# A change to a kernel

A Trainium2 kernel in Tile for eight cores. Each change is traced through the code before it is run; then its result is given, and at the end why.

## The inputs

From the reference program:

~~~python
kernel_name = 'mk_seq_preln_d2_jaxref_r4_ba83b3'
~~~

The reference program's inputs, by name, type and shape, before any split over the cores:

~~~text
L0_attn_x: bfloat16 [8, 512, 256]
L0_attn_Wq: bfloat16 [256, 256]
L0_attn_Aq: bfloat16 [256, 8]
L0_attn_Bq: bfloat16 [8, 256]
L0_attn_Wk: bfloat16 [256, 256]
L0_attn_Ak: bfloat16 [256, 8]
L0_attn_Bk: bfloat16 [8, 256]
L0_attn_Wv: bfloat16 [256, 256]
L0_attn_Av: bfloat16 [256, 8]
L0_attn_Bv: bfloat16 [8, 256]
L0_attn_Wp: bfloat16 [256, 256]
L0_ffn_gate_w: bfloat16 [8, 256]
L0_ffn_gate_bank: bfloat16 [8, 256, 512]
L0_ffn_up_bank: bfloat16 [8, 256, 512]
L0_ffn_down_bank: bfloat16 [8, 512, 256]
L1_attn_W_in: bfloat16 [3072, 256]
L1_attn_b_in: bfloat16 [3072]
L1_attn_W_out: bfloat16 [256, 1024]
L1_attn_b_out: bfloat16 [256]
L1_ffn_w_gate: bfloat16 [704, 256]
L1_ffn_w_up: bfloat16 [704, 256]
L1_ffn_w_down: bfloat16 [256, 704]
~~~

## The kernel

This version passes the check below.

~~~python
import numpy as np
from concourse import mybir
F32 = mybir.dt.float32
BF16 = mybir.dt.bfloat16
AF = mybir.ActivationFunctionType
ALU = mybir.AluOpType
AX = mybir.AxisListType
U16 = mybir.dt.uint16
T = 512
NT = 4
D = 256
GR = 128
Z_LO, Z_HI = 1e-25, 1e25
NE, NO = 8, 3
NSLOT = GR * (NE + NO)
ALL8 = ("core_a", "core_b", "hbm")
def input_shard_spec():
    return {
        "L0_attn_x": (ALL8, None, None),
        "L1_attn_W_in": (ALL8, None),
        "L1_attn_W_out": (None, ALL8),
        "L1_ffn_w_gate": (ALL8, None),
        "L1_ffn_w_up": (ALL8, None),
        "L1_ffn_w_down": (ALL8, None),
    }
def _bf16_split(v, n):
    import ml_dtypes
    parts, rest = [], np.asarray(v, np.float64)
    for _ in range(n):
        p = rest.astype(np.float32).astype(ml_dtypes.bfloat16)
        parts.append(p)
        rest = rest - p.astype(np.float64)
    return parts
def _consts():
    import ml_dtypes
    bf = ml_dtypes.bfloat16
    start = 2.0 ** (-(2.0 ** (-(np.log2(16) - 3))))
    slopes = np.array([start * start**i for i in range(16)])
    kaug = np.zeros((128, 4, T), bf)
    qaug = np.zeros((128, 1), np.float32)
    j = np.arange(T)
    for h in range(16):
        g, p = divmod(h, 4)
        parts = _bf16_split(-slopes[h] * j, 3)
        for r in range(3):
            kaug[32 * p + 16 + r, g, :] = parts[r]
    for p in range(4):
        qaug[32 * p + 16 : 32 * p + 19, 0] = 1.0
    f = np.arange(32, dtype=np.float32) / 31.0
    theta = (10000.0**f).astype(np.float32)
    pos = np.arange(T, dtype=np.float32)[None, :] / theta[:, None]
    cos = np.tile(np.cos(pos), (4, 1)).astype(bf)
    sn = np.sin(pos)
    sin = np.concatenate([sn, -sn, sn, -sn], 0).astype(bf)
    ident = np.eye(128).astype(bf)
    mask = (np.arange(128)[None, :] >= np.arange(128)[:, None]).astype(bf)
    tri = (np.arange(128)[None, :] > np.arange(128)[:, None]).astype(bf)
    identf = np.eye(128).astype(np.float32)
    mneg = np.where(np.arange(128)[None, :] > np.arange(128)[:, None], -1e30, 0.0).astype(bf)
    iota = np.tile(np.arange(GR * NE, dtype=np.uint16)[None, :], (128, 1))
    pidx = (np.arange(128)[:, None] + 128 * np.arange(NE)[None, :]).astype(np.float32)
    low = np.zeros((8, 8), np.float32)
    low[np.arange(8)[:, None] > np.arange(8)[None, :]] = 1.0
    sml = np.zeros((128, 88), np.float32)
    sml[:, 0:8] = np.arange(8, 0, -1)
    sml[:, 8:16] = GR * np.arange(8)
    sml[:, 16:80] = low.reshape(1, 64)
    sml[:, 80:88] = np.arange(8)
    cbf = np.concatenate([ident, mask, tri, mneg], 1)
    cs = np.concatenate([cos, sin], 1)
    cf = np.concatenate([qaug, pidx, sml, np.full((128, 4), -0.5, np.float32)], 1)
    return dict(cbf=cbf, cs=cs, cf=cf, identf=identf, iota=iota, kaug=kaug)
def kernel(tc, ins, outs):
    nc = tc.nc
    C = {k: nc.inline_tensor(v, name="cst_" + k) for k, v in _consts().items()}
    with tc.sbuf_pool(name="flags", bufs=1) as FP:
        rcs = FP.tile([128, 2, NT, 16], F32, name="rcs")
        flags = FP.tile([1, 8, 16], BF16, name="flags")
        bad = FP.tile([1, 1], F32, name="bad")
        badi = FP.tile([1, 1], mybir.dt.int32, name="badi")
        _body(tc, ins, outs[0], C, (rcs, flags, FP))
        nc.vector.tensor_reduce(out=bad[:], in_=flags[:].rearrange("p r f -> p (r f)"), axis=AX.X, op=ALU.max)
        nc.vector.tensor_copy(out=badi[:], in_=bad[:])
        rv = nc.values_load(badi[0:1, 0:1], min_val=0, max_val=1)
        with tc.If(rv > 0):
            _body(tc, ins, outs[0], C, None)
def _body(tc, ins, out, C, guard):
    import contextlib
    from concourse import bass
    nc = tc.nc
    with contextlib.ExitStack() as es:
        P1 = es.enter_context(tc.sbuf_pool(name="p1", bufs=1))
        W2 = es.enter_context(tc.sbuf_pool(name="w2", bufs=2))
        W4 = es.enter_context(tc.sbuf_pool(name="w4", bufs=5))
        PB = es.enter_context(tc.psum_pool(name="pb", bufs=2))
        PS = es.enter_context(tc.psum_pool(name="ps", bufs=1))
        p0cm = tc.sbuf_pool(name="p0", bufs=1)
        P0 = p0cm.__enter__()
        def big(dt=F32, n=1024):
            return PB.tile([128, n], dt, name="pbig", tag="pbig")
        flip = [0]
        def small(shape=(128, 512), dt=F32, tag="C"):
            if tag == "C":
                flip[0] ^= 1
                tag = "C%d" % flip[0]
            return PS.tile(list(shape), dt, name="ps" + tag, tag=tag)
        def cload(name, shape, dt, eng, pool=P1):
            t = pool.tile(shape, dt, name="c_" + name)
            eng.dma_start(out=t[:], in_=C[name][:])
            return t
        def sync_dep(a, b):
            tc.add_manual_dep(a.ins, b.ins.name, mybir.DependencyInfo(mybir.DependencyClass.Sync, mybir.DependencyReason.DATA), reason="order")
        warm = P0.tile([128, 1], F32, name="warm")
        nc.gpsimd.memset(warm[:], 1.0)
        nc.gpsimd.tensor_tensor(out=warm[:], in0=warm[:], in1=warm[:], op=ALU.pow)
        cbf = P1.tile([128, 4, 128], BF16, name="cbf")
        nc.scalar.dma_start(out=cbf[:].rearrange("p a b -> p (a b)"), in_=C["cbf"][:])
        ident, mask, tri, mneg = (cbf[:, i, :] for i in range(4))
        xb = P0.tile([128, NT, D], BF16, name="xb")
        nc.sync.dma_start(out=xb[:], in_=ins["L0_attn_x"][0].rearrange("(t p) d -> p t d", p=128))
        wnat = {n: P0.tile([128, 2, D], BF16, name="wnat" + n) for n in "qkv"}
        anat = P0.tile([128, 3, 2, 8], BF16, name="anat")
        bnat = P0.tile([8, 3, D], BF16, name="bnat")
        def ldw(n, eng):
            eng.dma_start(out=wnat[n][:], in_=ins["L0_attn_W" + n][:, :].rearrange("(c p) d -> p c d", p=128))
        def lda(n, eng):
            eng.dma_start(out=anat[:, "qkv".index(n)], in_=ins["L0_attn_A" + n][:, :].rearrange("(c p) r -> p c r", p=128))
            eng.dma_start(out=bnat[:, "qkv".index(n)], in_=ins["L0_attn_B" + n][:, :])
        ldw("q", nc.scalar)
        lda("q", nc.sync)
        lda("k", nc.sync)
        ldw("k", nc.sync)
        lda("v", nc.scalar)
        ldw("v", nc.scalar)
        cf = P1.tile([128, 101], F32, name="cf")
        nc.sync.dma_start(out=cf[:], in_=C["cf"][:])
        qaug, pidx, sml, mhalf = cf[:, 0:1], cf[:, 1:9], cf[:, 9:97], cf[:, 97:101]
        kaug = cload("kaug", [128, 4, T], BF16, nc.sync, P0)
        wp = P0.tile([128, 2, D], BF16, name="wp")
        nc.sync.dma_start(out=wp[:], in_=ins["L0_attn_Wp"][:, :].rearrange("(c p) d -> p c d", p=128))
        gw = P0.tile([8, D], BF16, name="gw")
        nc.sync.dma_start(out=gw[:], in_=ins["L0_ffn_gate_w"][:, :])
        win_s = P0.tile([128, 3, D], BF16, name="win_s")
        nc.sync.dma_start(out=win_s[:], in_=ins["L1_attn_W_in"][:, :].rearrange("(c p) d -> p c d", p=128))
        wo_s = P0.tile([128, 2, 128], BF16, name="wo_s")
        nc.sync.dma_start(out=wo_s[:], in_=ins["L1_attn_W_out"][:, :].rearrange("(c p) d -> p c d", p=128))
        NF = 512 + 704
        fw = P0.tile([88, NF], BF16, name="fw")
        bqk = P1.tile([24, 128], BF16, name="bqk")
        bo = P1.tile([1, D], BF16, name="bo")
        cs = P1.tile([128, 2 * T], BF16, name="cs")
        bT = P1.tile([128, 16], F32, name="bT")
        bvT = P1.tile([128, 8], BF16, name="bvT")
        crow = P1.tile([1, D], BF16, name="crow")
        cosT, sinT = cs[:, 0:T], cs[:, T : 2 * T]
        ones = P1.tile([128, 128], BF16, name="ones")
        nc.vector.memset(ones[:], 1.0)
        gball = P1.tile([128, 8, 2, 512], BF16, name="gball", tag="m0")
        uball = P1.tile([128, 8, 2, 512], BF16, name="uball", tag="m1")
        dball = P1.tile([128, 8, 4, D], BF16, name="dball", tag="m2")
        x = P1.tile([128, NT, D], F32, name="x")
        def ln_tile(t, tag):
            st = W2.tile([128, 6], F32, name="st", tag="st" + tag)
            mv = W2.tile([128, 2], F32, name="mv", tag="mv" + tag)
            nc.vector.bn_stats(out=st[:], in_=x[:, t, :])
            nc.vector.bn_aggr(out=mv[:], in_=st[:])
            rs = W2.tile([128, 1], F32, name="rs", tag="rs" + tag)
            nc.vector.tensor_scalar_add(rs[:], mv[:, 1:2], 1e-5)
            rstd = W2.tile([128, 1], F32, name="rstd", tag="rstd" + tag)
            nc.gpsimd.tensor_tensor(out=rstd[:], in0=rs[:], in1=mhalf[:, 0:1], op=ALU.pow)
            return mv, rstd
        def normalize(dst, t, tag, src=None):
            mv, rstd = ln_tile(t, tag)
            return nc.vector.tensor_scalar(out=dst, in0=x[:, t, :] if src is None else src, scalar1=mv[:, 0:1], scalar2=rstd[:, 0:1], op0=ALU.subtract, op1=ALU.mult)
        def transposed(dst, src, eng, tag="C"):
            pt = small((128, 2, 128), BF16, tag)
            for c in range(2):
                nc.tensor.transpose(pt[:, c, :], src[:, c * 128 : c * 128 + 128], ident)
            if eng is nc.scalar:
                return nc.scalar.copy(out=dst, in_=pt[:])
            return eng.tensor_copy(out=dst, in_=pt[:])
        wqk = {n: P0.tile([128, 2, 16, 32], BF16, name="wT" + n) for n in "qk"}
        for n in "qk":
            nc.gpsimd.memset(wqk[n][:], 0.0)
        wvT = P0.tile([128, 2, D], BF16, name="wTv")
        xn = P0.tile([128, NT, D], BF16, name="xn", tag="xn")
        xT0 = P0.tile([128, 2, T], BF16, name="xT", tag="xT")
        st = P0.tile([128, NT, 6], F32, name="st0")
        mv = P0.tile([128, NT, 2], F32, name="mv0")
        rs = P0.tile([128, NT], F32, name="rs0")
        rstd = P0.tile([128, NT], F32, name="rstd0")
        for t in range(NT):
            nc.vector.bn_stats(out=st[:, t, :], in_=xb[:, t, :])
        for t in range(NT):
            nc.vector.bn_aggr(out=mv[:, t, :], in_=st[:, t, :])
        nc.vector.tensor_scalar_add(rs[:], mv[:, :, 1], 1e-5)
        nc.gpsimd.tensor_tensor(out=rstd[:], in0=rs[:], in1=mhalf, op=ALU.pow)
        va = P0.tile([128, NT, 16, 17], BF16, name="va")
        nc.gpsimd.memset(va[:], 1.0)
        aT = P0.tile([8, 3, D], BF16, name="aT")
        pa = small((8, 3, D), BF16)
        for n in range(3):
            for c in range(2):
                nc.tensor.transpose(pa[:, n, c * 128 : (c + 1) * 128], anat[:, n, c, :], ident)
        nc.vector.tensor_scalar_mul(aT[:], pa[:], 2.0)
        for ni, n in enumerate("qkv"):
            pw = small((128, 2, D), tag="AB"[ni] if ni < 2 else "C")
            for kc in range(2):
                for oc in range(2):
                    nc.tensor.matmul(pw[:, kc, oc * 128 : oc * 128 + 128], lhsT=wnat[n][:, oc, kc * 128 : kc * 128 + 128], rhs=ident, start=kc + oc == 0, stop=False)
            for kc in range(2):
                nc.tensor.matmul(pw[:, kc, :], lhsT=bnat[:, ni, kc * 128 : kc * 128 + 128], rhs=aT[:, ni, :], start=False, stop=kc == 1)
            if n == "v":
                nc.scalar.copy(out=wvT[:], in_=pw[:])
            else:
                for kc in range(2):
                    (nc.scalar.copy if kc else nc.vector.tensor_copy)(out=wqk[n][:, kc, :, 0:16], in_=pw[:, kc, :].rearrange("p (h e) -> p h e", e=16))
        for t in range(NT):
            nc.vector.tensor_scalar(out=xn[:, t, :], in0=xb[:, t, :], scalar1=mv[:, t, 0:1], scalar2=rstd[:, t : t + 1], op0=ALU.subtract, op1=ALU.mult)
            last = transposed(xT0[:, :, t * 128 : t * 128 + 128], xn[:, t, :], nc.scalar if t % 2 else nc.vector)
        def rcp(layer, t, h, n):
            if guard is None:
                return W2.tile([128, n], F32, name="rc%d" % n)[:]
            return guard[0][:, layer, t, h : h + n]
        NPAIR = (4, 2, 1, 1)
        def attn_tile(t, score, score_nat, pv, scale, mask_eng):
            w = (t + 1) * 128
            if guard is None:
                for pr in range(8):
                    for i in range(2):
                        ps = big()
                        score_nat(ps[:, 0:w], i, pr)
                        nc.tensor.matmul(ps[:, t * 128 : w], lhsT=ident, rhs=mneg, start=False, stop=True)
                        nm = W2.tile([128, 1], F32, name="nm")
                        nc.vector.tensor_reduce(out=nm[:], in_=ps[:, 0:w], axis=AX.X, op=ALU.max)
                        nc.vector.tensor_scalar_mul(nm[:], nm[:], -scale)
                        pn = W4.tile([128, 2, 512], BF16, name="pn", tag="pt")
                        nc.scalar.activation(out=pn[:, 0, 0:w], in_=ps[:, 0:w], func=AF.Exp, scale=scale, bias=nm[:, 0:1])
                        pT = small((128, 4, 128), BF16)
                        for kb in range(t + 1):
                            nc.tensor.transpose(pT[:, kb, :], pn[:, 0, kb * 128 : kb * 128 + 128], ident)
                        nc.vector.tensor_copy(out=pn[:, 1, 0:w], in_=pT[:, 0 : t + 1, :].rearrange("p k q -> p (k q)"))
                        pv(pr, i, [(kb, pn[:, 1, kb * 128 : kb * 128 + 128]) for kb in range(t + 1)])
                return
            for u in range(8 // NPAIR[t]):
                prs = range(u * NPAIR[t], (u + 1) * NPAIR[t])
                ps = big()
                for pi, pr in enumerate(prs):
                    for kb in range(t + 1):
                        for i in range(2):
                            o = i * 512 + pi * w + kb * 128
                            pm = mask_eng is None and kb == t
                            if pm:
                                nc.tensor.matmul(ps[:, o : o + 128], lhsT=mneg, rhs=ident, start=True, stop=False)
                            score(ps[:, o : o + 128], i, pr, kb, not pm)
                pt = W4.tile([128, 2, 512], BF16, name="pt", tag="pt")
                tot = NPAIR[t] * w
                nc.scalar.activation(out=pt[:, :, 0:tot], in_=ps[:].rearrange("p (i n) -> p i n", i=2)[:, :, 0:tot], func=AF.Exp, scale=scale)
                if mask_eng is not None:
                    dg = pt[:, :, 0:tot].rearrange("p i (a n) -> p i a n", n=w)[:, :, :, t * 128 : w]
                    mb = mask.unsqueeze(1).unsqueeze(1).broadcast_to([128, 2, NPAIR[t], 128])
                    mask_eng.tensor_tensor(out=dg, in0=dg, in1=mb, op=ALU.mult)
                for pi, pr in enumerate(prs):
                    for i in range(2):
                        pv(pr, i, [(kb, pt[:, i, pi * w + kb * 128 : pi * w + kb * 128 + 128]) for kb in range(t + 1)])
        qT = P0.tile([128, 4, T], BF16, name="qT")
        kT = P0.tile([128, 4, T], BF16, name="kT")
        for g in range(4):
            pq = small()
            for kc in range(2):
                nc.tensor.matmul(pq[:], lhsT=wqk["q"][:, kc, 4 * g : 4 * g + 4, :].rearrange("p h e -> p (h e)"), rhs=xT0[:, kc, :], start=kc == 0, stop=kc == 1)
            nc.scalar.activation(out=qT[:, g, :], in_=pq[:], func=AF.Identity, bias=qaug[:, 0:1], scale=0.25)
            pk = small()
            for kc in range(2):
                nc.tensor.matmul(pk[:], lhsT=wqk["k"][:, kc, 4 * g : 4 * g + 4, :].rearrange("p h e -> p (h e)"), rhs=xT0[:, kc, :], start=kc == 0, stop=kc == 1)
            nc.vector.tensor_tensor(out=kT[:, g, :], in0=pk[:], in1=kaug[:, g, :], op=ALU.add)
        for t in range(NT):
            pv_ = small((128, D))
            for kc in range(2):
                nc.tensor.matmul(pv_[:], lhsT=xT0[:, kc, t * 128 : t * 128 + 128], rhs=wvT[:, kc, :], start=kc == 0, stop=kc == 1)
            nc.vector.tensor_copy(out=va[:, t, :, 0:16], in_=pv_[:].rearrange("p (h e) -> p h e", e=16))
        wpT = P0.tile([128, 2, D], BF16, name="wpT")
        pp = small((128, 2, D), BF16)
        for g in range(2):
            for c in range(2):
                nc.tensor.transpose(pp[:, g, c * 128 : c * 128 + 128], wp[:, c, g * 128 : g * 128 + 128], ident)
        nc.scalar.copy(out=wpT[:], in_=pp[:])
        gwT = P1.tile([128, 2, 8], BF16, name="gwT")
        pg = small((128, 2, 8), BF16)
        for c in range(2):
            nc.tensor.transpose(pg[:, c, :], gw[:, c * 128 : c * 128 + 128], ident[0:8, 0:8])
        nc.vector.tensor_copy(out=gwT[:], in_=pg[:])
        nc.gpsimd.tensor_copy(out=x[:], in_=xb[:])
        nc.gpsimd.memset(fw[:, 512:1216], 1.0)
        def after(i_):
            sync_dep(i_, last)
        identf = P0.tile([128, 128], F32, name="identf")
        iota = P0.tile([128, GR * NE], U16, name="iota")
        after(nc.sync.dma_start(out=identf[:], in_=C["identf"][:]))
        after(nc.sync.dma_start(out=iota[:], in_=C["iota"][:]))
        for e in range(0, 8, 2):
            for d_, nm in ((gball, "gate"), (uball, "up"), (dball, "down")):
                after(nc.sync.dma_start(out=d_[:, e : e + 2], in_=ins["L0_ffn_%s_bank" % nm][e : e + 2].rearrange("e (c p) h -> p e c h", p=128)))
        after(nc.sync.dma_start(out=fw[:, 0:256], in_=ins["L1_ffn_w_gate"][:, :]))
        after(nc.sync.dma_start(out=fw[:, 256:512], in_=ins["L1_ffn_w_up"][:, :]))
        after(nc.sync.dma_start(out=fw[0:32, 512:1216], in_=ins["L1_ffn_w_down"][:, :]))
        after(nc.sync.dma_start(out=cs[:], in_=C["cs"][:]))
        after(nc.sync.dma_start(out=bqk[:], in_=ins["L1_attn_b_in"][:].rearrange("(c p) -> c p", p=128)))
        after(nc.sync.dma_start(out=bo[:], in_=ins["L1_attn_b_out"][:].unsqueeze(0)))
        pay_a = [P0.tile([128, 384], BF16, name="pay_a%d" % kc) for kc in range(2)]
        pay_o = P0.tile([128, D], BF16, name="pay_o")
        pay_g = P0.tile([128, 2, 2, 88], BF16, name="pay_g")
        pay_d = P0.tile([88, 8, 32], BF16, name="pay_d")
        ev_a = [P1.tile([128, 8, 384], BF16, name="ev_a%d" % kc) for kc in range(2)]
        ev_o = P1.tile([128, 8, D], BF16, name="ev_o")
        ev_g = P1.tile([128, 8, 2, 2, 88], BF16, name="ev_g")
        ev_d = P1.tile([88, 8, 8, 32], BF16, name="ev_d")
        def quant(dst, src, parts, ncol, pool, tag, meng, segs, gate):
            nb = ncol // 16
            blk = lambda a: a.rearrange("p (b e) -> p b e", e=16)
            sc = pool.tile([parts, nb], F32, name="qsc", tag=tag + "sc")
            sync_dep(nc.vector.tensor_reduce(out=sc[:], in_=blk(src), axis=AX.X, op=ALU.max, apply_absolute_value=True), gate)
            nc.vector.tensor_scalar(out=sc[:], in0=sc[:], scalar1=1.0 / 6.0, scalar2=1e-12, op0=ALU.mult, op1=ALU.max)
            ri = pool.tile([parts, nb], F32, name="qri", tag=tag + "ri")
            nc.vector.reciprocal(ri[:], sc[:])
            nc.vector.tensor_scalar(out=ri[:], in0=ri[:], scalar1=1.0 - 2.0**-22, scalar2=None, op0=ALU.mult)
            xs = pool.tile([parts, ncol], F32, name="qx", tag=tag + "x")
            meng.tensor_tensor(out=blk(xs[:]), in0=blk(src), in1=ri[:].unsqueeze(2).broadcast_to([parts, nb, 16]), op=ALU.mult)
            cc = pool.tile([parts, ncol], F32, name="qc", tag=tag + "c")
            nc.scalar.activation(out=cc[:], in_=xs[:], func=AF.Abs, scale=float(2**22))
            xr = pool.tile([parts, ncol], F32, name="qr", tag=tag + "r")
            nc.vector.scalar_tensor_tensor(out=xr[:], in0=cc[:], scalar=float(2**22), in1=xs[:], op0=ALU.max, op1=ALU.add)
            nc.vector.scalar_tensor_tensor(out=xs[:], in0=cc[:], scalar=float(2**22), in1=xr[:], op0=ALU.max, op1=ALU.subtract, reverse1=True)
            b0 = 0
            for n_ in segs:
                sb_ = slice(b0, b0 + n_)
                meng.tensor_tensor(out=dst[:, b0 * 16 : b0 * 16 + n_ * 16].rearrange("p (e b) -> p b e", b=n_), in0=blk(xs[:])[:, sb_], in1=sc[:, sb_].unsqueeze(2).broadcast_to([parts, n_, 16]), op=ALU.mult)
                b0 += n_
        def fquant(dst, src, nb, tag, meng):
            n = nb * 16
            eb = lambda a: a.rearrange("p (e b) -> p e b", b=nb)
            bc = lambda a: a.unsqueeze(1).broadcast_to([128, 16, nb])
            am = F3.tile([128, nb], F32, name="am", tag=tag + "am")
            nc.vector.tensor_reduce(out=am[:], in_=src.rearrange("p (e b) -> p b e", b=nb), axis=AX.X, op=ALU.max, apply_absolute_value=True)
            sc = F3.tile([128, nb], BF16, name="sc", tag=tag + "sc")
            nc.vector.tensor_scalar(out=sc[:], in0=am[:], scalar1=1.0 / 6.0, scalar2=1e-12, op0=ALU.mult, op1=ALU.max)
            ri = F3.tile([128, nb], BF16, name="ri", tag=tag + "ri")
            with nc.allow_low_precision("block scales in bf16"):
                nc.vector.reciprocal(ri[:], sc[:])
            xs = F3.tile([128, n], BF16, name="xs", tag=tag + "xs")
            nc.vector.tensor_tensor(out=eb(xs[:]), in0=eb(src), in1=bc(ri[:]), op=ALU.mult)
            cu = F3.tile([128, n], U16, name="cu", tag=tag + "cu")
            nc.vector.tensor_scalar(out=cu[:], in0=xs[:].bitcast(U16), scalar1=0x7F80, scalar2=0x0040, op0=ALU.bitwise_and, op1=ALU.bitwise_or)
            nc.vector.tensor_scalar(out=cu[:], in0=cu[:], scalar1=float(0x3FC0), scalar2=float(0x300), op0=ALU.max, op1=ALU.add)
            cb_ = cu[:].bitcast(BF16)
            nc.vector.tensor_tensor(out=xs[:], in0=xs[:], in1=cb_, op=ALU.add)
            nc.vector.tensor_tensor(out=xs[:], in0=xs[:], in1=cb_, op=ALU.subtract)
            meng.tensor_tensor(out=eb(dst), in0=eb(xs[:]), in1=bc(sc[:]), op=ALU.mult)
        def prep_attn_weights():
            for kc in range(2):
                pw = small((128, 384), BF16, "B")
                for c in range(3):
                    nc.tensor.transpose(pw[:, c * 128 : c * 128 + 128], win_s[:, c, kc * 128 : kc * 128 + 128], ident)
                nc.vector.tensor_copy(out=pay_a[kc][:], in_=pw[:])
            pw = small((128, D), BF16, "B")
            for c in range(2):
                nc.tensor.transpose(pw[:, c * 128 : c * 128 + 128], wo_s[:, c, :], ident)
            nc.vector.tensor_copy(out=pay_o[:], in_=pw[:])
            with tc.collective(replica_groups=[list(range(8))], shared_outs=[ev_a[0][:], ev_a[1][:], ev_o[:]], sems=1) as cc:
                (recv,) = cc.sems
                for dst, src in ((ev_a[0][:], pay_a[0][:]), (ev_a[1][:], pay_a[1][:]), (ev_o[:], pay_o[:])):
                    cc.remote_dma_broadcast_einops(dst, src, remote_sem=recv, repeat="R p f -> S p R f")
                cc.wait_inc(recv, 48, acquire=[ev_a[0][:], ev_a[1][:], ev_o[:]])
        def prep_ffn_weights(routed):
            fq = P0.tile([88, NF], BF16, name="fq")
            quant(fq[:], fw[:], 88, NF, P0, "wq", nc.gpsimd, (16, 16, 44), routed)
            pw = small((128, 4, 88), BF16, "B")
            for m in range(2):
                for kc in range(2):
                    nc.tensor.transpose(pw[:, 2 * m + kc, :], fq[:, m * 256 + kc * 128 : m * 256 + kc * 128 + 128], ident[0:88, 0:88])
            nc.vector.tensor_copy(out=pay_g[:].rearrange("p m c f -> p (m c) f"), in_=pw[:])
            pw = small((88, 8, 32), BF16, "B")
            for c in range(8):
                nc.tensor.transpose(pw[:, c, :], fq[0:32, 512 + c * 88 : 512 + c * 88 + 88], ident[0:32, 0:32])
            nc.vector.tensor_copy(out=pay_d[:], in_=pw[:])
            with tc.collective(replica_groups=[list(range(8))], shared_outs=[ev_g[:], ev_d[:]], sems=1) as cc:
                (recv,) = cc.sems
                fl = lambda t, s: t[:].rearrange(s)
                cc.remote_dma_broadcast_einops(fl(ev_g, "p r m c f -> p r (m c f)"), fl(pay_g, "p m c f -> p (m c f)"), remote_sem=recv, repeat="R p f -> S p R f")
                cc.remote_dma_broadcast_einops(fl(ev_d, "p r m c -> p r (m c)"), fl(pay_d, "p m c -> p (m c)"), remote_sem=recv, repeat="R p f -> S p R f")
                cc.wait_inc(recv, 32, acquire=[ev_g[:], ev_d[:]])
        xT1 = P0.tile([128, 2, T], BF16, name="xT1", tag="xT1")
        xn1 = P0.tile([128, NT, D], BF16, name="xn1", tag="xn1")
        pl = P0.tile([128, NT, 8], F32, name="lg")
        ots = []
        for t in range(NT):
            po = small((128, 16, 17), tag="A")
            def score(ap, i, pr, kb, first, t=t):
                g, p = pr % 4, 32 * (2 * (pr // 4) + i)
                nc.tensor.matmul(ap, lhsT=kT[p : p + 32, g, kb * 128 : kb * 128 + 128], rhs=qT[p : p + 32, g, t * 128 : t * 128 + 128], start=True, stop=True)
            def score_nat(ap, i, pr, t=t):
                g, p = pr % 4, 32 * (2 * (pr // 4) + i)
                nc.tensor.matmul(ap, lhsT=qT[p : p + 32, g, t * 128 : t * 128 + 128], rhs=kT[p : p + 32, g, 0 : (t + 1) * 128], start=True, stop=False)
            def pv(pr, i, blocks, po=po):
                h = 4 * (pr % 4) + 2 * (pr // 4) + i
                for kb, b in blocks:
                    nc.tensor.matmul(po[:, h, :], lhsT=b, rhs=va[:, kb, h, :], start=kb == 0, stop=kb == len(blocks) - 1)
            attn_tile(t, score, score_nat, pv, 1.0, nc.vector)
            rc = rcp(0, t, 0, 16)
            nc.vector.reciprocal(rc, po[:, :, 16])
            ot = W4.tile([128, D], BF16, name="ot", tag="ot0")
            ots.append(ot)
            nc.vector.tensor_tensor(out=ot[:].rearrange("p (h e) -> p h e", e=16), in0=po[:, :, 0:16], in1=rc.unsqueeze(2).broadcast_to([128, 16, 16]), op=ALU.mult)
        for t in range(NT):
            ot = ots[t]
            oT = W2.tile([128, 2, 128], BF16, name="oT")
            transposed(oT[:], ot[:], nc.vector)
            py = small((128, D))
            for c in range(2):
                nc.tensor.matmul(py[:], lhsT=oT[:, c, :], rhs=wpT[:, c, :], start=c == 0, stop=c == 1)
            nc.vector.tensor_tensor(out=x[:, t, :], in0=x[:, t, :], in1=py[:], op=ALU.add)
            normalize(xn1[:, t, :], t, "b")
            transposed(xT1[:, :, t * 128 : t * 128 + 128], xn1[:, t, :], nc.vector)
            pg = small((128, 8))
            for kc in range(2):
                nc.tensor.matmul(pg[:], lhsT=xT1[:, kc, t * 128 : t * 128 + 128], rhs=gwT[:, kc, :], start=kc == 0, stop=kc == 1)
            nc.vector.tensor_copy(out=pl[:, t, :], in_=pg[:])
        prep_attn_weights()
        b48 = lambda a: a.unsqueeze(2).broadcast_to([128, NT, 8])
        mx = P1.tile([128, NT], F32, name="mx")
        wt = P1.tile([128, NT, 8], F32, name="wt")
        oh = P1.tile([128, NT, 8], BF16, name="oh")
        nc.vector.tensor_reduce(out=mx[:], in_=pl[:], axis=AX.X, op=ALU.max)
        nc.vector.tensor_tensor(out=wt[:], in0=pl[:], in1=b48(mx[:]), op=ALU.is_ge)
        nc.vector.tensor_tensor(out=wt[:], in0=wt[:], in1=sml[:, 0:8].unsqueeze(1).broadcast_to([128, NT, 8]), op=ALU.mult)
        nc.vector.tensor_reduce(out=mx[:], in_=wt[:], axis=AX.X, op=ALU.max)
        nc.vector.tensor_tensor(out=oh[:], in0=wt[:], in1=b48(mx[:]), op=ALU.is_equal)
        pr_ = small((128, NT, 8))
        for t in range(NT):
            for j in range(t + 1):
                nc.tensor.matmul(pr_[:, t, :], lhsT=(tri if j == t else ones[:]), rhs=oh[:, j, :], start=j == 0, stop=j == t)
        pc = small((128, 8))
        for j in range(NT):
            nc.tensor.matmul(pc[:], lhsT=ones[:], rhs=oh[:, j, :], start=j == 0, stop=j == NT - 1)
        bt8 = lambda a: a.unsqueeze(1).broadcast_to([128, NT, 8])
        gm = P0.tile([128, NT, NSLOT], BF16, name="gm")
        xg = P0.tile([128, 2, NSLOT], BF16, name="xg")
        gt = P0.tile([128, NE + NO, T], BF16, name="gt")
        y = P0.tile([128, NE + NO, D], BF16, name="y")
        def select(sv):
            nc.vector.tensor_tensor(out=sv[:], in0=sv[:], in1=oh[:], op=ALU.mult)
            slot = P0.tile([128, NT], F32, name="slot%d" % len(slots))
            nc.vector.tensor_reduce(out=slot[:], in_=sv[:], axis=AX.X, op=ALU.add)
            slots.append(slot)
            return slot
        def gather(slot, i0, s0, n):
            for t in range(NT):
                last_ = nc.vector.tensor_scalar(out=gm[:, t, s0 : s0 + n], in0=iota[:, i0 : i0 + n], scalar1=slot[:, t : t + 1], scalar2=None, op0=ALU.is_equal)
            for kc in range(2):
                pgt = small((128, n))
                for t in range(NT):
                    nc.tensor.matmul(pgt[:], lhsT=xn1[:, t, kc * 128 : kc * 128 + 128], rhs=gm[:, t, s0 : s0 + n], start=t == 0, stop=t == NT - 1)
                nc.scalar.copy(out=xg[:, kc, s0 : s0 + n], in_=pgt[:])
            return last_
        def slot_rows(slot, i):
            psl = small()
            for t in range(NT):
                nc.tensor.matmul(psl[:, t * 128 : t * 128 + 128], lhsT=slot[:, t : t + 1].broadcast_to([128, 128]), rhs=identf[:], start=True, stop=True)
            srow = P0.tile([128, T], U16, name="srow%d" % i)
            nc.scalar.copy(out=srow[:], in_=psl[:])
            return srow
        slots = []
        sv = P0.tile([128, NT, 8], F32, name="sv")
        over = P0.tile([128, NT, 8], F32, name="over")
        nc.vector.tensor_scalar(out=over[:], in0=pr_[:], scalar1=float(GR), scalar2=4096.0, op0=ALU.is_ge, op1=ALU.mult)
        nc.vector.tensor_tensor(out=sv[:], in0=pr_[:], in1=bt8(sml[:, 8:16]), op=ALU.add)
        nc.vector.tensor_tensor(out=sv[:], in0=sv[:], in1=over[:], op=ALU.add)
        slot1 = select(sv)
        gather(slot1, 0, 0, 512)
        ntl = P0.tile([128, 8], F32, name="ntl")
        nc.vector.tensor_scalar(out=ntl[:], in0=pc[:], scalar1=1.0 / GR, scalar2=(GR - 1.0) / GR - 0.5 + 0.5 / GR, op0=ALU.mult, op1=ALU.add)
        rank = P0.tile([128, NT, 8], F32, name="rank")
        nc.vector.tensor_copy(out=rank[:], in_=pr_[:])
        routed = gather(slot1, 512, 512, 512)
        nc.vector.tensor_scalar(out=ntl[:], in0=ntl[:], scalar1=float(2**23), scalar2=-float(2**23), op0=ALU.add, op1=ALU.add)
        nc.vector.tensor_scalar(out=ntl[:], in0=ntl[:], scalar1=-1.0, scalar2=0.0, op0=ALU.add, op1=ALU.max)
        pre = P0.tile([128, 8, 8], F32, name="pre")
        nc.vector.tensor_tensor(out=pre[:], in0=ntl[:].unsqueeze(1).broadcast_to([128, 8, 8]), in1=sml[:, 16:80].rearrange("p (a b) -> p a b", a=8), op=ALU.mult)
        st8 = P0.tile([128, 8], F32, name="st8")
        nc.vector.tensor_reduce(out=st8[:], in_=pre[:], axis=AX.X, op=ALU.add)
        inc = P0.tile([1, 8], F32, name="inc")
        nc.vector.tensor_tensor(out=inc[:], in0=st8[0:1, :], in1=ntl[0:1, :], op=ALU.add)
        cmp_ = P0.tile([1, NO, 8], F32, name="cmp")
        nc.vector.tensor_tensor(out=cmp_[:], in0=inc[:].unsqueeze(1).broadcast_to([1, NO, 8]), in1=sml[0:1, 80 : 80 + NO].unsqueeze(2).broadcast_to([1, NO, 8]), op=ALU.is_le)
        eid = P0.tile([1, NO], F32, name="eid")
        nc.vector.tensor_reduce(out=eid[:], in_=cmp_[:], axis=AX.X, op=ALU.add)
        eidi = P0.tile([1, NO], mybir.dt.int32, name="eidi")
        nc.vector.tensor_scalar(out=eidi[:], in0=eid[:], scalar1=7.0, scalar2=1024.0, op0=ALU.min, op1=ALU.mult)
        nc.vector.tensor_scalar(out=st8[:], in0=st8[:], scalar1=float(GR), scalar2=float(-GR), op0=ALU.mult, op1=ALU.add)
        nc.vector.tensor_scalar(out=over[:], in0=over[:], scalar1=-1.0, scalar2=4096.0, op0=ALU.mult, op1=ALU.add)
        nc.vector.tensor_tensor(out=rank[:], in0=rank[:], in1=over[:], op=ALU.add)
        nc.vector.tensor_tensor(out=rank[:], in0=rank[:], in1=bt8(st8[:]), op=ALU.add)
        slot2 = select(rank)
        gather(slot2, 0, GR * NE, GR * NO)
        srow1 = slot_rows(slot1, 1)
        srow2 = slot_rows(slot2, 2)
        gbf = gball[:].rearrange("p e c h -> p (e c h)")
        ubf = uball[:].rearrange("p e c h -> p (e c h)")
        dbf = dball[:].rearrange("p e c h -> p (e c h)")
        pX = [small((128, 2, D)) for _ in range(2)]
        if flip[0]:
            pX.reverse()
        def scatter(j):
            for t in range(NT):
                nc.tensor.matmul(pX[t // 2][:, t % 2, :], lhsT=gt[:, j, t * 128 : t * 128 + 128], rhs=y[:, j, :], start=j == 0 and t % 2 == 0, stop=j == NE + NO - 1 and t % 2 == 1)
        for j in range(NE + NO):
            pa = big()
            if j < NE:
                for hc in range(4):
                    for m, wb in ((0, gball), (1, uball)):
                        o = m * 512 + hc * 128
                        for kc in range(2):
                            nc.tensor.matmul(pa[:, o : o + 128], lhsT=wb[:, j, kc, hc * 128 : hc * 128 + 128], rhs=xg[:, kc, j * GR : j * GR + GR], start=kc == 0, stop=kc == 1)
            else:
                off = nc.tensor.value_load(eidi[0:1, j - NE : j - NE + 1], min_val=0, max_val=7 * 1024)
                for m, wb in ((0, gbf), (1, ubf)):
                    for kc in range(2):
                        nc.tensor.matmul(pa[:, m * 512 : m * 512 + 512], lhsT=xg[:, kc, j * GR : j * GR + GR], rhs=wb[:, bass.ds(off + kc * 512, 512)], start=kc == 0, stop=kc == 1)
            sl = W2.tile([128, 512], BF16, name="sl")
            nc.scalar.activation(out=sl[:], in_=pa[:, 0:512], func=AF.Silu)
            hT = W2.tile([128, 4, 128], BF16, name="hT")
            hg = hT if j < NE else W2.tile([128, 4, 128], BF16, name="hg")
            nc.vector.tensor_tensor(out=hg[:].rearrange("p c s -> p (c s)"), in0=sl[:], in1=pa[:, 512:1024], op=ALU.mult)
            if j >= NE:
                ph = small((128, 4, 128), BF16, "B")
                for c in range(4):
                    nc.tensor.transpose(ph[:, c, :], hg[:, c, :], ident)
                nc.vector.tensor_copy(out=hT[:], in_=ph[:])
            nc.vector.tensor_scalar(out=gt[:, j, :], in0=(srow1 if j < NE else srow2)[:], scalar1=pidx[:, j % NE : j % NE + 1], scalar2=None, op0=ALU.is_equal)
            py = small((128, D), tag="AB"[j % 2] if j < NE else "A")
            for c in range(4):
                nc.tensor.matmul(py[:], lhsT=hT[:, c, :], rhs=dball[:, j, c, :] if j < NE else dbf[:, bass.ds(off + c * 256, 256)], start=c == 0, stop=c == 3)
            nc.scalar.copy(out=y[:, j, :], in_=py[:])
            if j >= 1:
                scatter(j - 1)
            if j == 7:
                prep_ffn_weights(routed)
        scatter(NE + NO - 1)
        for t in range(NT):
            nc.vector.tensor_tensor(out=x[:, t, :], in0=x[:, t, :], in1=pX[t // 2][:, t % 2, :], op=ALU.add)
        pb_ = small((128, 24), BF16, "B")
        nc.tensor.transpose(pb_[:], bqk[:], ident[0:24, 0:24])
        nc.vector.tensor_copy(out=bT[:], in_=pb_[:, 0:16])
        nc.vector.tensor_copy(out=bvT[:], in_=pb_[:, 16:24])
        pcr = small((1, D), tag="B")
        for c in range(8):
            nc.tensor.matmul(pcr[:], lhsT=bvT[:, c : c + 1], rhs=ev_o[:, c, :], start=c == 0, stop=c == 7)
        nc.vector.tensor_tensor(out=crow[:], in0=pcr[:], in1=bo[:], op=ALU.add)
        p0cm.__exit__(None, None, None)
        L1 = es.enter_context(tc.sbuf_pool(name="l1", bufs=1, reuse_waits="tile"))
        L4 = es.enter_context(tc.sbuf_pool(name="l4", bufs=4, reuse_waits="tile"))
        L2 = es.enter_context(tc.sbuf_pool(name="l2", bufs=2, reuse_waits="tile"))
        F3 = es.enter_context(tc.sbuf_pool(name="f3", bufs=3, reuse_waits="tile"))
        evf = [ev_a[kc][:].rearrange("p r f -> p (r f)") for kc in range(2)]
        qk = P1.tile([128, 16, T], BF16, name="qk", tag="m0")
        sw = P1.tile([128, 16, T], BF16, name="sw", tag="m1")
        rk = P1.tile([128, 8, T], BF16, name="rk", tag="m2")
        rq = L1.tile([128, 2, 8, T], BF16, name="rq")
        vt = L1.tile([128, NT, 16, 65], BF16, name="vt")
        nc.scalar.copy(out=vt[:, :, :, 64:65].rearrange("p t h o -> p (t h o)"), in_=ones[:, 0:64])
        ob = L1.tile([128, NT, D], BF16, name="ob")
        xT2 = L1.tile([128, 2, T], BF16, name="xT2")
        st = L1.tile([128, NT, 6], F32, name="st2")
        mv = L1.tile([128, NT, 2], F32, name="mv2")
        rs = L1.tile([128, NT], F32, name="rs2")
        rstd = L1.tile([128, NT], F32, name="rstd2")
        xn2 = L1.tile([128, NT, D], BF16, name="xn2")
        for t in range(NT):
            nc.vector.bn_stats(out=st[:, t, :], in_=x[:, t, :])
        for t in range(NT):
            nc.vector.bn_aggr(out=mv[:, t, :], in_=st[:, t, :])
        nc.vector.tensor_scalar_add(rs[:], mv[:, :, 1], 1e-5)
        nc.gpsimd.tensor_tensor(out=rstd[:], in0=rs[:], in1=mhalf, op=ALU.pow)
        for t in range(NT):
            nc.vector.tensor_scalar(out=xn2[:, t, :], in0=x[:, t, :], scalar1=mv[:, t, 0:1], scalar2=rstd[:, t : t + 1], op0=ALU.subtract, op1=ALU.mult)
            transposed(xT2[:, :, t * 128 : t * 128 + 128], xn2[:, t, :], nc.scalar)
        for i in range(2):
            nc.gpsimd.memset(rq[64 * (1 - i) : 64 * (1 - i) + 64, i], 0.0)
        tags = ["B", "C0", "C1"]
        n_ = 0
        adds = []
        def rope_add():
            g, t1 = adds.pop(0)
            for i in range(2):
                hp = slice(64 * i, 64 * i + 64)
                nc.vector.tensor_tensor(out=rq[hp, i, 2 * g : 2 * g + 2], in0=t1[hp, 0:2], in1=sw[hp, 4 * g : 4 * g + 2], op=ALU.add)
            nc.gpsimd.tensor_tensor(out=rk[:, 2 * g : 2 * g + 2], in0=t1[:, 2:4], in1=sw[:, 4 * g + 2 : 4 * g + 4], op=ALU.add)
        for g in range(4):
            for s_, cc_ in enumerate((2 * g, 2 * g + 1, 8 + 2 * g, 9 + 2 * g)):
                pq = PS.tile([128, T], F32, name="pq", tag=tags[n_ % 3])
                n_ += 1
                for kc in range(2):
                    nc.tensor.matmul(pq[:], lhsT=evf[kc][:, cc_ * 128 : cc_ * 128 + 128], rhs=xT2[:, kc, :], start=kc == 0, stop=kc == 1)
                nc.scalar.activation(out=qk[:, 4 * g + s_, :], in_=pq[:], func=AF.Identity, bias=bT[:, cc_ : cc_ + 1])
            gs = slice(4 * g, 4 * g + 4)
            t1 = L2.tile([128, 4, T], BF16, name="t1")
            t2 = L2.tile([128, 4, T], BF16, name="t2")
            cb = cosT.unsqueeze(1).broadcast_to([128, 4, T])
            sb = sinT.unsqueeze(1).broadcast_to([128, 4, T])
            nc.vector.tensor_tensor(out=t2[:], in0=qk[:, gs], in1=cb, op=ALU.mult)
            nc.vector.tensor_tensor(out=t1[:], in0=qk[:, gs], in1=sb, op=ALU.mult)
            for blk in range(4):
                src = (blk ^ 1) * 32
                nc.sync.dma_start(out=sw[blk * 32 : blk * 32 + 32, gs], in_=t2[src : src + 32])
            adds.append((g, t1))
            if g:
                rope_add()
        rope_add()
        for t in range(NT):
            for hf in range(2):
                pv_ = PS.tile([128, T], F32, name="pv_", tag=tags[n_ % 3])
                n_ += 1
                for kc in range(2):
                    nc.tensor.matmul(pv_[:], lhsT=xT2[:, kc, t * 128 : t * 128 + 128], rhs=evf[kc][:, 2048 + hf * 512 : 2048 + hf * 512 + 512], start=kc == 0, stop=kc == 1)
                nc.scalar.copy(out=vt[:, t, hf * 8 : hf * 8 + 8, 0:64], in_=pv_[:].rearrange("p (h e) -> p h e", e=64))
        def attend(t):
            ot = L4.tile([128, 1024], BF16, name="ot1")
            cur = {}
            def score(ap, i, pr, kb, first):
                nc.tensor.matmul(ap, lhsT=rk[:, pr, kb * 128 : kb * 128 + 128], rhs=rq[:, i, pr, t * 128 : t * 128 + 128], start=first, stop=True)
            def score_nat(ap, i, pr):
                nc.tensor.matmul(ap, lhsT=rq[:, i, pr, t * 128 : t * 128 + 128], rhs=rk[:, pr, 0 : (t + 1) * 128], start=True, stop=False)
            def pv(pr, i, blocks):
                h = 2 * pr + i
                if h % 4 == 0:
                    cur["po"] = small((128, 4, 65), tag="A")
                po = cur["po"]
                for kb, b in blocks:
                    nc.tensor.matmul(po[:, h % 4, :], lhsT=b, rhs=vt[:, kb, h, :], start=kb == 0, stop=kb == len(blocks) - 1)
                if h % 4 == 3:
                    rc = rcp(1, t, h - 3, 4)
                    nc.vector.reciprocal(rc, po[:, :, 64])
                    nc.vector.tensor_tensor(out=ot[:, (h - 3) * 64 : (h + 1) * 64].rearrange("p (h e) -> p h e", e=64), in0=po[:, :, 0:64], in1=rc.unsqueeze(2).broadcast_to([128, 4, 64]), op=ALU.mult)
            attn_tile(t, score, score_nat, pv, 0.125, nc.gpsimd if t >= 2 else None)
            return ot
        def ffn(t, ot):
            X = ("C0", "C1", "C0", "A")[t]
            late = t >= 2
            def evac(dst, src):
                if late:
                    nc.scalar.copy(out=dst, in_=src)
                else:
                    nc.vector.tensor_copy(out=dst, in_=src)
            pt = small((128, 8, 128), BF16, X)
            for c in range(8):
                nc.tensor.transpose(pt[:, c, :], ot[:, c * 128 : c * 128 + 128], ident)
            oT = F3.tile([128, 8, 128], BF16, name="oT1")
            evac(oT[:], pt[:])
            py = small((128, D), tag=X)
            for c in range(8):
                nc.tensor.matmul(py[:], lhsT=oT[:, c, :], rhs=ev_o[:, c, :], start=c == 0, stop=False)
            nc.tensor.matmul(py[:], lhsT=ones[0:1, :], rhs=crow[:], start=False, stop=True)
            nc.vector.tensor_tensor(out=x[:, t, :], in0=x[:, t, :], in1=py[:], op=ALU.add)
            xn3 = F3.tile([128, D], BF16, name="xnf")
            normalize(xn3[:].rearrange("p (e b) -> p b e", b=16), t, "d", x[:, t, :].rearrange("p (b e) -> p b e", e=16))
            xq = F3.tile([128, D], BF16, name="xq")
            fquant(xq[:], xn3[:], 16, "fx", nc.vector)
            xqT = F3.tile([128, 2, 128], BF16, name="xqT")
            transposed(xqT[:], xq[:], nc.scalar if late else nc.vector, X)
            h = F3.tile([128, 704], BF16, name="h")
            if late:
                up = F3.tile([128, 704], BF16, name="up")
            for hf in range(4):
                tag = X if hf % 2 == 0 else "B"
                pa = big() if t == 3 and hf % 2 else small((128, 512), tag=tag)
                for m in range(2):
                    for kc in range(2):
                        nc.tensor.matmul(pa[:, m * 176 : m * 176 + 176], lhsT=xqT[:, kc, :], rhs=ev_g[:, hf * 2 : hf * 2 + 2, m, kc, :], start=kc == 0, stop=kc == 1)
                be = lambda a: a.rearrange("p (b e) -> p b e", e=16)
                hv = h[:].rearrange("p (e b) -> p b e", b=44)[:, hf * 11 : hf * 11 + 11, :]
                if late:
                    nc.scalar.activation(out=hv, in_=be(pa[:, 0:176]), func=AF.Silu)
                    nc.scalar.copy(out=up[:].rearrange("p (e b) -> p b e", b=44)[:, hf * 11 : hf * 11 + 11, :], in_=be(pa[:, 176:352]))
                else:
                    sg = F3.tile([128, 176], F32, name="sg")
                    nc.scalar.activation(out=sg[:], in_=pa[:, 0:176], func=AF.Tanh, scale=0.5)
                    nc.vector.scalar_tensor_tensor(out=sg[:], in0=sg[:], scalar=1.0, in1=pa[:, 0:176], op0=ALU.add, op1=ALU.mult)
                    nc.vector.scalar_tensor_tensor(out=hv, in0=be(sg[:]), scalar=0.5, in1=be(pa[:, 176:352]), op0=ALU.mult, op1=ALU.mult)
            if late:
                nc.vector.tensor_tensor(out=h[:], in0=h[:], in1=up[:], op=ALU.mult)
            hq = F3.tile([128, 704], BF16, name="hq")
            fquant(hq[:], h[:], 44, "fh", nc.vector)
            pt = small((88, 8, 128), BF16, X)
            for c in range(8):
                nc.tensor.transpose(pt[:, c, :], hq[:, c * 88 : c * 88 + 88], ident)
            hqT = F3.tile([88, 8, 128], BF16, name="hqT")
            evac(hqT[:], pt[:])
            py = small((128, D), tag=X)
            for c in range(8):
                nc.tensor.matmul(py[:], lhsT=hqT[:, c, :], rhs=ev_d[:, :, c, :], start=c == 0, stop=c == 7)
            nc.vector.tensor_tensor(out=ob[:, t, :], in0=x[:, t, :], in1=py[:], op=ALU.add)
        ots = [attend(0), attend(1)]
        ffn(0, ots[0])
        ots.append(attend(2))
        ffn(1, ots[1])
        ots.append(attend(3))
        if guard is not None:
            rcs, flags, FP = guard
            rf = rcs[:].rearrange("p l t h -> p (l t h)")
            lo = FP.tile([128, 128], F32, name="lo")
            nc.vector.tensor_scalar(out=lo[:], in0=rf, scalar1=Z_LO, scalar2=None, op0=ALU.is_ge)
            nc.vector.scalar_tensor_tensor(out=lo[:], in0=rf, scalar=Z_HI, in1=lo[:], op0=ALU.is_le, op1=ALU.mult)
            okr = FP.tile([128, 1], F32, name="okr")
            nc.vector.tensor_reduce(out=okr[:], in_=lo[:], axis=AX.X, op=ALU.min)
            okb = FP.tile([128, 1], BF16, name="okb")
            nc.vector.tensor_copy(out=okb[:], in_=okr[:])
            pk_ = big()[0:1, 0:16]
            nc.tensor.matmul(pk_, lhsT=okb[:], rhs=ones[:, 0:16], start=True, stop=True)
            mybad = FP.tile([1, 16], BF16, name="mybad")
            nc.vector.tensor_scalar(out=mybad[:], in0=pk_, scalar1=127.5, scalar2=None, op0=ALU.is_lt)
        ffn(2, ots[2])
        ffn(3, ots[3])
        every = P1.tile([128, NT, 8, D], BF16, name="every", tag="m1")
        shared = [every[:]]
        if guard is not None:
            shared.append(guard[1][:])
        with tc.collective(replica_groups=[list(range(8))], shared_outs=shared, sems=NT + 1) as cc:
            for t in range(NT):
                cc.remote_dma_broadcast_einops(every[:, t], ob[:, t, :], remote_sem=cc.sems[t], repeat="R p f -> S p R f")
                cc.wait_inc(cc.sems[t], 16, acquire=[every[:, t]])
                trig = cc.last_trigger
                if t == 0 and guard is not None:
                    n_ = cc.remote_dma_broadcast_einops(flags[:], mybad[:], remote_sem=cc.sems[NT], repeat="R p f -> S p R f")
                    cc.wait_inc(cc.sems[NT], n_, acquire=[flags[:]])
        for t in range(NT):
            st_ = (nc.sync if t % 2 else nc.scalar).dma_start(out=out[:, t * 128 : t * 128 + 128, :].rearrange("r p d -> p r d"), in_=every[:, t])
            if t == 2:
                sync_dep(st_, trig)
~~~

## The check

Each version is built for the chip and then run in the instruction-level simulator with its race detector on. The run must end, and the outputs must be finite and agree with the reference within bounds. A version can fail by a data race, a semaphore race, a deadlock, NaN or inf, wrong values, a read of memory that it has not written, or a refusal by the build. The simulator fills memory that was never written with NaN and refuses most reads of bytes that still belong to an earlier tile. Tile gives a tile its slot at its first write; tiles of one tag take their slots in the order in which the code first writes them, while other ready work may be reordered; a deadlock over slots is found when the kernel is built. The race detector takes semaphore waits and drains, with what follows from them, as order. Queue order serves between TensorE's matmuls and transposes, except in the row-tile case below; on another engine it does not order a compute instruction's write after an earlier compute instruction's read, whatever the distance. It also counts as data races, when nothing orders them, two engines on one PSUM bank and 32-partition quadrant, reads included; two matmuls from different row tiles of one tiling mode into one bank and quadrant; and two Pool instructions in which different Q7 cores both read or both write the same 16 partitions, the cores being counted from each operand's start partition. A wait on an engine's compute instruction covers its earlier compute instructions. Most reads of SBUF or PSUM bytes last written under another tensor's name are refused, padding included.

## Change 1, to the kernel above

~~~diff
--- before.py
+++ after.py
@@ -236,7 +236,7 @@
                         nc.vector.tensor_scalar_mul(nm[:], nm[:], -scale)
                         pn = W4.tile([128, 2, 512], BF16, name="pn", tag="pt")
                         nc.scalar.activation(out=pn[:, 0, 0:w], in_=ps[:, 0:w], func=AF.Exp, scale=scale, bias=nm[:, 0:1])
-                        pT = small((128, 4, 128), BF16)
+                        pT = small((128, 4, 128), BF16, "B")
                         for kb in range(t + 1):
                             nc.tensor.transpose(pT[:, kb, :], pn[:, 0, kb * 128 : kb * 128 + 128], ident)
                         nc.vector.tensor_copy(out=pn[:, 1, 0:w], in_=pT[:, 0 : t + 1, :].rearrange("p k q -> p (k q)"))
@@ -633,7 +633,7 @@
             def pv(pr, i, blocks):
                 h = 2 * pr + i
                 if h % 4 == 0:
-                    cur["po"] = small((128, 4, 65), tag="A")
+                    cur["po"] = small((128, 4, 65), tag=("A", "C1")[h // 4 % 2])
                 po = cur["po"]
                 for kb, b in blocks:
                     nc.tensor.matmul(po[:, h % 4, :], lhsT=b, rhs=vt[:, kb, h, :], start=kb == 0, stop=kb == len(blocks) - 1)
@@ -644,7 +644,7 @@
             attn_tile(t, score, score_nat, pv, 0.125, nc.gpsimd if t >= 2 else None)
             return ot
         def ffn(t, ot):
-            X = ("C0", "C1", "C0", "A")[t]
+            X = ("C0", "B", "C0", "A")[t]
             late = t >= 2
             def evac(dst, src):
                 if late:
@@ -671,8 +671,8 @@
             if late:
                 up = F3.tile([128, 704], BF16, name="up")
             for hf in range(4):
-                tag = X if hf % 2 == 0 else "B"
-                pa = big() if t == 3 and hf % 2 else small((128, 512), tag=tag)
+                odd = hf % 2 and late
+                pa = big() if odd and t == 3 else small((128, 512), tag="B" if odd else X)
                 for m in range(2):
                     for kc in range(2):
                         nc.tensor.matmul(pa[:, m * 176 : m * 176 + 176], lhsT=xqT[:, kc, :], rhs=ev_g[:, hf * 2 : hf * 2 + 2, m, kc, :], start=kc == 0, stop=kc == 1)
~~~

### Trace

1. The hunks in order.
 - Hunk 1: the fallback's `pT` moves from the alternating C0/C1 tags to tag "B".
 - Hunk 2: layer 1's `po` alternates between "A" and "C1" by `h // 4 % 2`.
 - Hunk 3: `ffn(1)` has X = "B" where it had "C1".
 - Hunk 4: `odd = hf % 2 and late`. Early tiles keep every `pa` in X. Late tiles use "B" or `big()` for odd `hf`.

2. PSUM space. `big()` is 128 x 1024 fp32, 4 KiB or two banks, with two slots, so four banks. Tags A, B, C0 and C1 have one buffer of one bank each. `po` of (128, 4, 65) fp32 is 1040 bytes. `pT` is 4*128*2 = 1024 bytes. `pa` of 512 fp32 is 2048 bytes. No tag is added and the total stays at eight banks.

3. Hunk 1: does dropping the flips change later tags? `small` flips only when tag == "C". `attn_tile` with `guard is None` made 8 * 2 = 16 flips per tile, an even count. Every later default call therefore gets the same C0 or C1, and the `if flip[0]: pX.reverse()` test sees the same value. The fast path never calls that line.

4. Is B free when `pT` is first written? In layer 0 the earlier B tile is the `pw` of "k", and its readers are the two copies into `wqk["k"]`, written earlier in the code. `po` sits in A. Each `pT` is read by one `tensor_copy` into `pn[:, 1, 0:w]`, then the next `pT` may take the bank. `prep_attn_weights` takes B after the loop. In layer 1, B's earlier tiles include `pb_`, `pcr`, `pq` and `pv_`, each with its readers already written. No B tile stays open around `pT`.

5. Hunk 2 by hand. `pv` runs with h = 2*pr + i ascending in both paths: h=0 gives 0 → "A"; h=4 gives 1 → "C1"; h=8 gives 2 % 2 = 0 → "A"; h=12 gives 1 → "C1". The index `po[:, h % 4, :]` and the division at `h % 4 == 3` still name the tile in `cur`. The A tile of h=0..3 has its last reads at h=3, so h=8 waits only on earlier instructions.

6. Can C1 be held when `po` wants it? Fallback `pT` no longer visits C1. `ffn(1)` has left it too. The `pX` tiles end with the adds into `x`; `xT2` transposes and the `pq`/`pv_` tiles end with ScalarE reads. `attend(0)` to `attend(3)` all come after those reads in the code. No slot cycle forms, since every release depends only on earlier lines.

7. Accumulation in `po`. Each head opens with `start=kb == 0`, clearing the bank's bits, and finishes before the next head opens. The PSUM page of the Trainium skill says bits are cleared, not data, so finished columns survive. With two banks the same heads share a bank as before: four per tile.

8. Hunks 3 and 4. For t=0, `late` is False, so hf=0..3 all use C0; for t=1 all four use B. The chain is `pt`, `evac`, `py`, add into `x`, `transposed`, four `pa`, `pt`, `py`: each tile is read before its successor in the tag is written. A `pa` has readers Tanh (ScalarE), then two VectorE operations; the first needs `sg` from Tanh and the second needs its result, so the two engines do not read the bank together.

9. For t=2, hf=1 gives odd True: "B", even gives C0. For t=3, odd gives `big()` and even gives A. These equal the old choices. `pa[:, 0:352]` fits either form. `ffn(2)` meets B after `ffn(1)` has read out its last `py` into `ob`.

10. Row tiles: does B now mix them unordered? In `ffn(1)` the K=1 matmul `lhsT=ones[0:1, :]` follows eight K=128 matmuls into the same `py`, the sequence that C1 carried. It moves along with its whole group and no foreign matmul enters the bank, because the next B tile waits for the add that reads `py`. Layer 0's K=8 `bnat` matmuls in B are followed by evacuations before any `pT` transpose.

11. Legality and values. Transposes write BF16 with BF16 inputs into B; VectorE and ScalarE read PSUM; GpSimd reads none. No arithmetic, shape or semaphore changes, and the collectives are untouched.

12. The riskiest access is `po` in C1 beside the fallback's `pT`; it is closed by `small((128, 4, 128), BF16, "B")` together with X = "B" in `ffn(1)`, whose B tiles are drained in code order. The forecast is a pass.

Verdict before the run: it passes the check (chance of passing: 93 in 100).

### Result

The version passed the check.

## Why change 1 passed

A near version deadlocked:

~~~text
concourse.bass_interp.DeadlockException: Deadlock detected!
Tile psC1_4836 (needed by I-4837, InstMatmult from kernel.py::241) is waiting for a slot of tag 'C1' of pool 'ps' (bufs=1); all of that tag's slots are held by psC1_4814.
Tile pn_4898 (needed by I-4899, InstActivation from kernel.py::238) is waiting for a slot of tag 'pt' of pool 'w4' (bufs=5); all of that tag's slots are held by pn_4834, pn_4846, pn_4861, pn_4874, pn_4886.
Tile pbig_4920 (needed by I-4921, InstMatmult from kernel.py::632) is waiting for a slot of tag 'pbig' (without tag= or offset=, a tile's tag is its name) of pool 'pb' (bufs=2); all of that tag's slots are held by pbig_4892, pbig_4907.
[cut]
~~~

From that version to this one:

~~~diff
--- before.py
+++ after.py
@@ -237,5 +237,5 @@
                         pn = W4.tile([128, 2, 512], BF16, name="pn", tag="pt")
                         nc.scalar.activation(out=pn[:, 0, 0:w], in_=ps[:, 0:w], func=AF.Exp, scale=scale, bias=nm[:, 0:1])
-                        pT = small((128, 4, 128), BF16)
+                        pT = small((128, 4, 128), BF16, "B")
                         for kb in range(t + 1):
                             nc.tensor.transpose(pT[:, kb, :], pn[:, 0, kb * 128 : kb * 128 + 128], ident)
~~~

The place that could most easily have broken is the fallback body, `guard is None`, in layer 1. Change 1 sends heads 4 to 7 and 12 to 15 to a `po` in tag "C1", and that tile stays open until `h % 4 == 3` reads it. Between its heads the same loop allocates one `pT` per head. Tag "C1" has one slot (`bufs=1`).

The line that keeps it right is `pT = small((128, 4, 128), BF16, "B")`. The near version differs only there. Its `small((128, 4, 128), BF16)` alternates C0 and C1, so three consecutive `pT` tiles (heads 5 to 7) must meet C1 while `po` holds it.

The message fits: `psC1_4836`, needed by the transpose `InstMatmult`, waits for a slot held by `psC1_4814`, which the code makes that `po`, since no other C1 tile stays open across heads there. `po` is freed only after head 7, which needs the blocked transposes. The queue behind then fills: five `pn` tiles of tag `pt`, then both `pbig` slots. With "B", each `pT` is copied out by `tensor_copy` before the next, and no B tile stays open across heads.

The deciding rule, a tile waiting for its tag's slot, is stated in the message; the lifetimes come from the code.

On a chip. No chip run of this version is shown, and a pass in the simulator leaves that open.

The trace in hindsight. The forecast was right. Step 6 decided it with "Fallback `pT` no longer visits C1", and step 4 checked that B is free around each `pT`.

Step 12 gives too much credit with "together with `X = "B"` in `ffn(1)`": the near version differs from this one only in the `pT` line, so it already had that choice and still deadlocked. By the code, `ffn(1)` writes no tile between the heads of an open `po`, so the `pT` line is what closes this hazard; no run shown tests that line without the choice.

Step 4's list of B tiles for layer 1 leaves out those of `ffn(1)`, written before `attend(3)`; step 8 shows them read out in code order. The recounted figures hold: eight banks, 1040 bytes, 1024 bytes, 16 flips per tile. The result settles the slot doubts for the build.

To carry over. When an accumulator that stays open across loop trips moves to another single-slot tag, check every tile allocated inside those trips, on the fallback path as well, including helpers that alternate tags by default.
